# A change to a kernel

A Trainium2 kernel in Tile. Each change is traced through the code before it is run; then its result is given, and at the end why.

## The inputs

From the reference program:

~~~python
kernel_name = 'mk_conv_preact_d2_conv_nhwc768_6fa7ff'
def setup_inputs(seed: int = 0):
    np.random.seed(seed)
    _w = jnp.asarray
    def _rec_inputs():
        import jax
        import jax.numpy as jnp
        _gk = jax.random.key(seed)
        x = -0.0005963 + 1.001 * jax.random.normal(jax.random.fold_in(_gk, 1), (4, 32, 32, 768), jnp.float32)
        return x
    x = _rec_inputs()
    def _L0_conv_setup():
        import jax, jax.numpy as jnp
        import numpy as np
        NUM_HEADS = 12
        def _get_rel_pos(size: int, rel_pos: jnp.ndarray) -> jnp.ndarray:
            coords = jnp.arange(size)[:, None] - jnp.arange(size)[None, :] + (size - 1)
            return rel_pos[coords]
        key = jax.random.key(seed)
        ks = jax.random.split(key, 6)
        C = 768
        hd = C // NUM_HEADS
        H = W = 32
        x = jax.random.normal(ks[0], (4, H, W, C), dtype=jnp.float32)
        Wqkv = jax.random.normal(ks[1], (C, 3 * C), dtype=jnp.float32) * 0.02
        Wproj = jax.random.normal(ks[2], (C, C), dtype=jnp.float32) * 0.02
        bproj = jax.random.normal(ks[3], (C,), dtype=jnp.float32) * 0.02
        rel_pos_h = jax.random.normal(ks[4], (2 * H - 1, hd), dtype=jnp.float32) * 0.02
        rel_pos_w = jax.random.normal(ks[5], (2 * W - 1, hd), dtype=jnp.float32) * 0.02
        return {'x': x, 'Wqkv': Wqkv, 'Wproj': Wproj, 'bproj': bproj, 'rel_pos_h': rel_pos_h, 'rel_pos_w': rel_pos_w}
    _L0_conv_all = _L0_conv_setup()
    _L0_conv_in = {k: v for k, v in _L0_conv_all.items() if k in ('Wqkv', 'Wproj', 'bproj', 'rel_pos_h', 'rel_pos_w', )}
    del _L0_conv_all
    def _L1_conv_setup():
        import jax, jax.numpy as jnp
        import numpy as np
        NUM_HEADS = 12
        def _rel_index(size):
            return jnp.arange(size)[:, None] - jnp.arange(size)[None, :] + (size - 1)
        key = jax.random.key(seed)
        ks = jax.random.split(key, 7)
        B, H, W, C = (192, 14, 14, 768)
        d = C // NUM_HEADS
        L = 2 * 14 - 1
        return {'x': jax.random.normal(ks[0], (B, H, W, C), dtype=jnp.float32), 'qkv_w': jax.random.normal(ks[1], (3 * C, C), dtype=jnp.float32) * 0.02, 'qkv_b': jax.random.normal(ks[2], (3 * C,), dtype=jnp.float32) * 0.02, 'proj_w': jax.random.normal(ks[3], (C, C), dtype=jnp.float32) * 0.02, 'proj_b': jax.random.normal(ks[4], (C,), dtype=jnp.float32) * 0.02, 'rel_pos_h': jax.random.normal(ks[5], (L, d), dtype=jnp.float32) * 0.02, 'rel_pos_w': jax.random.normal(ks[6], (L, d), dtype=jnp.float32) * 0.02}
    _L1_conv_all = _L1_conv_setup()
    _L1_conv_in = {k: v for k, v in _L1_conv_all.items() if k in ('qkv_w', 'qkv_b', 'proj_w', 'proj_b', 'rel_pos_h', 'rel_pos_w', )}
    del _L1_conv_all
    return {
        "x": x,
        "L0_conv_Wqkv": _L0_conv_in["Wqkv"],
        "L0_conv_Wproj": _L0_conv_in["Wproj"],
        "L0_conv_bproj": _L0_conv_in["bproj"],
        "L0_conv_rel_pos_h": _L0_conv_in["rel_pos_h"],
        "L0_conv_rel_pos_w": _L0_conv_in["rel_pos_w"],
        "L1_conv_qkv_w": _L1_conv_in["qkv_w"],
        "L1_conv_qkv_b": _L1_conv_in["qkv_b"],
        "L1_conv_proj_w": _L1_conv_in["proj_w"],
        "L1_conv_proj_b": _L1_conv_in["proj_b"],
        "L1_conv_rel_pos_h": _L1_conv_in["rel_pos_h"],
        "L1_conv_rel_pos_w": _L1_conv_in["rel_pos_w"],
    }
~~~

## The kernel

This version passes the check below.

~~~python
from contextlib import ExitStack
import concourse.bass as bass
import concourse.tile as tile
from concourse import mybir
from concourse._compat import with_exitstack
FP = mybir.dt.float32
AF = mybir.ActivationFunctionType
ALU = mybir.AluOpType
ENGINES = {getattr(mybir.EngineType, e) for e in ("PE", "DVE", "Activation", "Pool", "SP")}
P = 128
B, HW, C = 4, 32, 768
S = HW * HW
NH, D = 12, 64
NC = C // P
NT = S // P
NG, GS = 32, C // 32
EPS = 1e-5
SCALE = D ** -0.5
HALF = 512
LAYERS = 2
NP = NH // 2
FULL = 2 * HW - 1
BIG = 3.0e38
NX, NY = 2 * NC, NC + NC // 2
TOP, LOW = slice(0, D), slice(D, P)
@with_exitstack
def attention_blocks(ctx: ExitStack, tc: tile.TileContext, a: dict, out: bass.AP):
    nc = tc.nc
    PSUM = bass.MemoryType.PSUM
    const = ctx.enter_context(tc.tile_pool(name="const", bufs=1))
    wpool = ctx.enter_context(tc.tile_pool(name="weights", bufs=1))
    wopool = ctx.enter_context(tc.tile_pool(name="wo", bufs=2))
    xpool = ctx.enter_context(tc.tile_pool(name="x", bufs=1))
    apool = ctx.enter_context(tc.tile_pool(name="attn", bufs=6))
    qkpool = ctx.enter_context(tc.tile_pool(name="qk", bufs=2))
    vpool = ctx.enter_context(tc.tile_pool(name="v", bufs=3))
    scpool = ctx.enter_context(tc.tile_pool(name="sc", bufs=6))
    tmppool = ctx.enter_context(tc.tile_pool(name="tmp", bufs=1))
    tbpool = ctx.enter_context(tc.tile_pool(name="tb", bufs=2))
    ptpool = ctx.enter_context(tc.tile_pool(name="pt", bufs=2))
    relpool = ctx.enter_context(tc.tile_pool(name="rel", bufs=2))
    iopool = ctx.enter_context(tc.tile_pool(name="io", bufs=4))
    small = ctx.enter_context(tc.tile_pool(name="small", bufs=4))
    dram = ctx.enter_context(tc.tile_pool(name="scratch", bufs=1, space=bass.MemoryType.DRAM))
    dram2 = ctx.enter_context(tc.tile_pool(name="scratch2", bufs=2, space=bass.MemoryType.DRAM))
    ps_s = ctx.enter_context(tc.tile_pool(name="ps_s", bufs=2, space=PSUM))
    ps_m = ctx.enter_context(tc.tile_pool(name="ps_m", bufs=2, space=PSUM))
    mid = [dram.tile([C, S], FP, tag=f"mid{b}", name=f"mid{b}") for b in range(B)]
    srcs = [[a["x"][b] for b in range(B)], mid]
    dsts = [mid, [out[b] for b in range(B)]]
    images = [(l, b) for l in range(LAYERS) for b in range(B)]
    NI = len(images)
    NPAIR = NI * NP
    w_of, wo_of = {}, {}
    tiles = [xpool.tile([P, HALF], FP, tag=f"x{k}", name=f"x{k}") for k in range(NX + NY)]
    x_of, y_of = {0: tiles[:NX]}, {0: tiles[NX:]}
    def make_room(im):
        x, y = x_of[im - 1], y_of[im - 1]
        x_of[im] = y[NC:] + x[:NC] + y[:3]
        y_of[im] = y[3:NC] + x[NC:]
    def load_x(im, c, i, to=None):
        l, b = images[im]
        to = x_of[im][i * NC + c] if to is None else to
        nc.sync.dma_start(
            out=to, in_=srcs[l][b][c * P : (c + 1) * P, i * HALF : (i + 1) * HALF]
        )
    def load_w(g, which):
        im, pair = divmod(g, NP)
        if which == 2:
            w = wpool.tile([P, NC, 2 * P], FP, tag="wv", name=f"wv_{g}")
            src = a[f"wv{images[im][0]}"][pair // 2]
        else:
            w = wpool.tile([P, NC, P], FP, tag=f"w{which}", name=f"w_{g}_{which}")
            src = a[f"wqk{images[im][0]}"][pair, which]
        w_of[g, which] = w
        nc.sync.dma_start(out=w, in_=src.rearrange("p (c o) -> p c o", c=NC))
    for c in range(NC):
        for i in range(2):
            load_x(0, c, i)
    for which in range(3):
        load_w(0, which)
    tabs = {}
    def load_table(l):
        tabs[l] = const.tile([P, 2, 2 * HW], FP, tag="tab", name=f"tab{l}")
        nc.gpsimd.memset(tabs[l], 0.0)
        for i, ax in enumerate("hw"):
            src = a[f"rel{ax}{l}"]
            nc.sync.dma_start(out=tabs[l][:, i, FULL - src.shape[1] : FULL], in_=src)
    def scale_table(l):
        tab = tabs[l]
        for i, ax in enumerate("hw"):
            n = a[f"rel{ax}{l}"].shape[1]
            if n < FULL:
                nc.gpsimd.tensor_copy(
                    tab[:, i, : FULL - n],
                    tab[:, i, FULL - n : FULL - n + 1].to_broadcast([P, FULL - n]),
                )
        nc.gpsimd.tensor_scalar(tab, tab, 1.0 / SCALE, None, ALU.mult)
        tabs[l] = tab.rearrange("p a r -> p (a r)")
    load_table(0)
    scale_table(0)
    bo = []
    for l in range(LAYERS):
        t = const.tile([P, NC], FP, tag=f"bo{l}", name=f"bo{l}")
        nc.sync.dma_start(out=t, in_=a[f"bo{l}"])
        bo.append(t)
    bqkv = const.tile([P, 3, NP], FP, tag="bqkv", name="bqkv")
    nc.sync.dma_start(out=bqkv, in_=a["bqkv1"].rearrange("p (k n) -> p k n", k=3))
    mv_of = {
        im: const.tile([P, NC, 2], FP, tag=f"mv{im}", name=f"mv_{im}") for im in range(NI)
    }
    half_stats = {}
    def stats(im, c, i, x):
        if i == 0:
            half_stats[im] = small.tile([P, 2, 6], FP, tag="st", name=f"st_{im}_{c}")
        st = half_stats[im]
        nc.vector.bn_stats(st[:, i, :], x)
        if i == 1:
            nc.vector.bn_aggr(mv_of[im][:, c, :], st.rearrange("p i s -> p (i s)"))
    def norm(im):
        per = dram2.tile([C, 2], FP, tag="per", name=f"per_{im}")
        back = dram2.tile([C, 2], FP, tag="back", name=f"back_{im}")
        g = small.tile([NG, 2, GS, 2], FP, tag="g", bufs=1, name=f"g_{im}")
        st = small.tile([NG, 2, 6], FP, tag="gst", bufs=1, name=f"gst_{im}")
        mv = small.tile([NG, 3, 2], FP, tag="gmv", bufs=1, name=f"gmv_{im}")
        nrm = small.tile([P, NC, 2], FP, tag="nrm", bufs=2, name=f"nrm_{im}")
        queue = nc.sync if im else nc.scalar
        def gather():
            queue.dma_start(out=per.rearrange("(c p) s -> p c s", p=P), in_=mv_of[im])
        def by_group():
            queue.dma_start(out=g[:, 0, :, :], in_=per.rearrange("(g k) s -> g k s", k=GS))
        def groups():
            for k in range(2):
                nc.vector.bn_stats(st[:, k, :], g[:, 0, :, k])
                nc.vector.bn_aggr(mv[:, k, :], st[:, k, :])
            nc.vector.tensor_scalar(mv[:, 2, 0:1], mv[:, 0, 1:2], mv[:, 1, 0:1], EPS, ALU.add, ALU.add)
            nc.scalar.activation(mv[:, 2, 1:2], mv[:, 2, 0:1], AF.Sqrt)
        def inverses():
            nc.vector.reciprocal(mv[:, 2, 0:1], mv[:, 2, 1:2])
            for k, x in enumerate((mv[:, 0, 0:1], mv[:, 2, 0:1])):
                nc.vector.tensor_copy(g[:, 1, :, k], x.to_broadcast([NG, GS]))
            queue.dma_start(out=back.rearrange("(g k) s -> g k s", k=GS), in_=g[:, 1, :, :])
        def spread():
            queue.dma_start(out=nrm, in_=back.rearrange("(c p) s -> p c s", p=P))
        def apply(c, i):
            x = x_of[im][i * NC + c]
            (nc.gpsimd if im else nc.vector).tensor_scalar(
                x, x, nrm[:, c, 0:1], nrm[:, c, 1:2], ALU.subtract, ALU.mult
            )
        return {1: gather, 2: by_group, 4: groups, 5: inverses, 7: spread}, apply
    qk_of, v_of, rel_of, t_of = {}, {}, {}, {}
    def plain(g):
        return g % NP == 0 or g == 1
    def add(to, t, x, bias=None):
        if bias is None:
            nc.vector.tensor_tensor(to, t, x, ALU.add)
        else:
            nc.vector.scalar_tensor_tensor(to, t, bias, x, ALU.add, ALU.add)
    def project_in(g, unit):
        im, pair = divmod(g, NP)
        xs, ys = x_of[im], y_of[im]
        if unit == 0:
            for which in range(2):
                tag = "qk"[which]
                qk_of[g, which] = qkpool.tile([P, S], FP, tag=tag, name=f"{tag}_{g}")
        if plain(g):
            which, i = divmod(unit, 2)
            w, x = w_of[g, which], xs[i * NC : (i + 1) * NC]
        else:
            w, x = (
                (w_of[g, 0], xs[:NC]), (w_of[g, 4], ys[NC:]),
                (w_of[g, 3], xs[NC:]), (w_of[g, 1], ys[:NC]),
            )[unit]
        t = ps_m.tile([P, 2, HALF], FP, tag="m", name=f"pj_{g}_{unit}")
        for c in range(len(x)):
            for a in range(2):
                rows = slice(a * D, (a + 1) * D)
                nc.tensor.matmul(
                    t[:, a, :], lhsT=w[rows, c, :], rhs=x[c][rows, :],
                    start=(c == 0), stop=(c == len(x) - 1),
                )
            if c < len(x) - 1:
                yield True
        by = lambda x: x.rearrange("p (m a) -> p a m", a=4)
        t = [by(t[:, a, :]) for a in range(2)]
        q = [by(qk_of[g, 0][:, i * HALF : (i + 1) * HALF]) for i in range(2)]
        k = qk_of[g, 1].rearrange("p (a m) -> p a m", a=4)
        k = [k[:, :, i * P : (i + 1) * P] for i in range(2)]
        bias = [None, None]
        if images[im][0]:
            bias = [bqkv[:, which, pair : pair + 1] for which in range(2)]
        if plain(g):
            to = k[i]
            if which == 0:
                to = qk_of[g, 0][:, i * HALF : (i + 1) * HALF].rearrange("p (m a) -> p m a", a=4)
                t = [x.rearrange("p a m -> p m a") for x in t]
            if images[im][0] == 0:
                nc.scalar.copy(to, t[0])
            else:
                nc.scalar.activation(to, t[0], AF.Identity, bias=bias[which])
            add(to, t[1], to)
        elif unit == 0:
            nc.scalar.copy(k[0], t[0])
            add(q[0], t[1], k[0], bias[0])
        elif unit == 1:
            add(k[0], t[0], k[0])
            add(k[0], t[1], k[0])
        elif unit == 2:
            add(k[1], t[0], k[0])
            add(q[1], t[1], k[1], bias[0])
        else:
            add(k[1], t[0], k[1], bias[1])
            add(k[0], t[0], k[0], bias[1])
            nc.vector.tensor_tensor(k[0], k[0], t[1], ALU.subtract)
        if unit in ((0, 1) if plain(g) else (0, 2)):
            (later if g else mid).append(lambda: positions(g, 1 if unit else 0))
        if g + 1 < NPAIR:
            if unit == (1 if plain(g) else 0):
                later.append(lambda: load_w(g + 1, 0))
            if unit == 3:
                early.append(lambda: load_w(g + 1, 1))
        yield True
    def sum_weights(g):
        w = w_of[g, 0], w_of[g, 1]
        w3 = w_of[g, 3] = wpool.tile([P, NC, P], FP, tag="w3", name=f"w_{g}_3")
        w4 = w_of[g, 4] = wpool.tile([P, NC // 2, P], FP, tag="w4", name=f"w_{g}_4")
        def first():
            nc.scalar.copy(w3[TOP], w[1][LOW])
        def second():
            nc.vector.tensor_tensor(w3[TOP], w3[TOP], w[1][TOP], ALU.add)
            nc.gpsimd.tensor_tensor(w3[LOW], w3[TOP], w[0][TOP], ALU.subtract)
            nc.vector.tensor_tensor(w4[TOP], w3[TOP, :3], w[0][TOP, :3], ALU.subtract)
            nc.vector.tensor_tensor(w4[LOW], w3[TOP, 3:], w[0][TOP, 3:], ALU.subtract)
            nc.gpsimd.tensor_tensor(w3[LOW], w[0][LOW], w3[LOW], ALU.subtract)
            nc.gpsimd.tensor_tensor(w[1][TOP], w[0][TOP], w[1][TOP], ALU.subtract)
        return first, second
    def sum_input(im, n):
        xs, ys = x_of[im], y_of[im]
        if n < NC:
            a, b, y, z = xs[n], xs[NC + n], ys[n], ys[NC + n % 3]
            nc.scalar.copy(y[LOW], b[TOP])
            nc.vector.tensor_tensor(y[TOP], b[LOW], y[LOW], ALU.subtract)
            if n < 3:
                nc.vector.tensor_tensor(z[TOP], y[TOP], a[TOP], ALU.add)
                nc.vector.tensor_tensor(y[LOW], y[TOP], a[TOP], ALU.add)
                nc.vector.tensor_tensor(y[LOW], y[LOW], a[LOW], ALU.subtract)
            else:
                nc.vector.tensor_tensor(z[LOW], y[TOP], a[TOP], ALU.add)
                nc.vector.tensor_tensor(y[LOW], z[LOW], a[LOW], ALU.subtract)
            return
        for c in range(3 * (n - NC), 3 * (n - NC) + 3):
            a, b = xs[c], xs[NC + c]
            (nc.gpsimd if c < 3 else nc.vector).tensor_tensor(b[TOP], b[TOP], a[TOP], ALU.subtract)
    def project_values(g, i):
        im, pair = divmod(g, NP)
        xs, w = x_of[im], w_of[g, 2]
        if i == 0:
            for h in range(2):
                v_of[g + h] = vpool.tile([P, NT, P], FP, tag="v", name=f"v_{g + h}")
        t = ps_m.tile([P, 2, 2, 2 * P], FP, tag="m", name=f"pv_{g}_{i}")
        for k in range(2):
            at = 2 * (i % 2) + k
            for c in range(NC):
                for a in range(2):
                    rows = slice(a * D, (a + 1) * D)
                    nc.tensor.matmul(
                        t[:, a, k, :],
                        lhsT=xs[i // 2 * NC + c][rows, at * P : (at + 1) * P], rhs=w[rows, c, :],
                        start=(c == 0), stop=(c == NC - 1),
                    )
                if c % 2 and (k, c) != (1, NC - 1):
                    yield True
        for h in range(2):
            to = v_of[g + h][:, 2 * i : 2 * i + 2, :]
            cols = slice(h * P, (h + 1) * P)
            part = v_of[g + h][:, 2 * i + 4 : 2 * i + 6, :] if i < 2 and g else to
            if i < 2 or g == 0:
                nc.scalar.copy(part, t[:, 0, :, cols])
            else:
                nc.vector.tensor_tensor(to, t[:, 0, :, cols], to, ALU.add)
            nc.vector.tensor_tensor(to, t[:, 1, :, cols], part, ALU.add)
        if i == 3 and g + 2 < NPAIR:
            later.append(lambda: load_w(g + 2, 2))
        yield True
    def positions(g, i):
        l = images[g // NP][0]
        q = qk_of[g, 0]
        if i == 0:
            t_of[g] = dram2.tile([S, 2 * P], FP, tag="tdr", name=f"tdr_{g}")
            rel_of[g] = relpool.tile([P, 2, 2, NT, HW], FP, tag="rel", name=f"rel_{g}")
        ps = ps_m.tile([P, 2, 4, P], FP, tag="m", name=f"tp_{g}_{i}")
        for j in range(4):
            for h in range(2):
                rows = slice(h * D, (h + 1) * D)
                at = 4 * i + j
                nc.tensor.matmul(
                    ps[:, h, j, :], lhsT=q[rows, at * P : (at + 1) * P], rhs=tabs[l][rows, :],
                    start=True, stop=True,
                )
        t = tmppool.tile([P, 4, 2, P], FP, tag="tmp", name=f"t_{g}_{i}")
        nc.scalar.copy(t, ps.rearrange("p h j r -> p j h r"))
        td = t_of[g]
        nc.scalar.dma_start(
            out=td[i * HALF : (i + 1) * HALF, :].rearrange("(j p) r -> p j r", p=P),
            in_=t.rearrange("p j h r -> p j (h r)"),
        )
        if i == 1:
            later.append(lambda: diagonals(g))
    def diagonals(g):
        td = t_of[g]
        for h in range(2):
            for ax in range(2):
                for y in range(4):
                    at = HW * y * 2 * P + h * P + HW - 1 + 2 * HW * ax - (y if ax == 0 else 0)
                    src = bass.AP(
                        td.tensor, td.offset + at,
                        [[2 * P - ax, HW], [P * 2 * P - (4 if ax == 0 else 0), NT], [1, HW]],
                    )
                    (nc.scalar if h and not g else nc.sync).dma_start(out=rel_of[g][32 * y : 32 * y + 32, h, ax, :, :], in_=src)
    sc_of, st_of, tb_of, pt_of, attn_of = {}, {}, {}, {}, {}
    def biases(g, n):
        rel = rel_of[g]
        for h in range(2):
            sc = scpool.tile([P, HW, HW], FP, tag="sc", name=f"sc_{g}_{n}_{h}")
            sc_of[g, n, h] = sc
            shape = [P, 4, 8, HW]
            nc.gpsimd.tensor_tensor(
                sc.rearrange("p (a k) (u l) -> p a l (k u)", a=4, l=8),
                rel[:, h, 0, n, :].unsqueeze(1).unsqueeze(2).to_broadcast(shape),
                rel[:, h, 1, n, :].rearrange("p (l a) -> p a l", a=4).unsqueeze(3).to_broadcast(shape),
                ALU.add,
            )
    def scores(g, n):
        q, k = qk_of[g, 0], qk_of[g, 1]
        ps = [ps_s.tile([P, S], FP, tag="s", name=f"s_{g}_{n}_{h}") for h in range(2)]
        for i in range(2):
            cols = slice(i * HALF, (i + 1) * HALF)
            for h in range(2):
                rows = slice(h * D, (h + 1) * D)
                nc.tensor.matmul(
                    ps[h][:, cols], lhsT=q[rows, n * P : (n + 1) * P], rhs=k[rows, cols],
                    start=True, stop=True,
                )
        scale = SCALE if g // NP < B else SCALE * SCALE
        st = small.tile([P, 3, 2], FP, tag="sm", name=f"sm_{g}_{n}")
        st_of[g, n] = st
        for h in range(2):
            sc = sc_of[g, n, h].rearrange("p k j -> p (k j)")
            nc.vector.tensor_tensor_reduce(
                out=sc, in0=ps[h], in1=sc, scale=-scale, scalar=BIG, op0=ALU.add, op1=ALU.min,
                accum_out=st[:, 0, h : h + 1],
            )
            nc.scalar.activation(
                sc, sc, AF.Exp, bias=st[:, 0, h : h + 1], scale=-1.0,
                accum_out=st[:, 1, h : h + 1],
            )
    def divide(g, n):
        st = st_of[g, n]
        nc.vector.reciprocal(st[:, 2, :], st[:, 1, :])
        for h in range(2):
            sc = sc_of[g, n, h].rearrange("p k j -> p (k j)")
            nc.gpsimd.tensor_scalar(sc, sc, st[:, 2, h : h + 1], 1.0, ALU.mult, ALU.mult)
    def turn(g, n):
        quarter, j = divmod(n, 2)
        for h in range(2):
            if j == 0:
                tb_of[h] = tbpool.tile([P, HW, 2, HW], FP, tag="tb", name=f"tb_{g}_{n}_{h}")
            tb = tb_of[h]
            nc.vector.transpose(tb[:, :, j, :], sc_of[g, n, h])
            if j == 1:
                td = dram2.tile([P, S * 2], FP, tag=f"td{h}", name=f"td_{g}_{n}_{h}")
                nc.sync.dma_start(out=td, in_=tb.rearrange("p k n i -> p (k n i)"))
                (behind if quarter % 2 else behind2).append(
                    lambda queue=None, h=h, td=td: read_back(g, quarter, h, td, queue)
                )
    def read_back(g, quarter, h, td, queue=None):
        pt = ptpool.tile([P, 4, NT, 2 * HW], FP, tag=f"pt{h}", name=f"pt_{g}_{quarter}_{h}")
        pt_of[g, quarter, h] = pt
        (queue or nc.sync).dma_start(
            out=pt.rearrange("p r k t -> p r (k t)"),
            in_=td.rearrange("(r j) (a t) -> (j a) r t", r=4, a=4),
        )
    def weigh(g, quarters):
        if quarters[0] == 0:
            attn_of[g] = apool.tile([P, S], FP, tag="attn", name=f"attn_{g}")
        n = len(quarters)
        av = ps_m.tile([P, S], FP, tag="m", name=f"av_{g}_{quarters[0]}")[:, : n * 2 * P]
        for at, quarter in enumerate(quarters):
            for k in range(NT):
                for h in range(2):
                    rows = slice(h * D, (h + 1) * D)
                    nc.tensor.matmul(
                        av[rows, at * 2 * P : (at + 1) * 2 * P], lhsT=v_of[g][:, k, rows],
                        rhs=pt_of[g, quarter, h][:, :, k, :], start=(k == 0), stop=(k == NT - 1),
                    )
        at = quarters[0] * 2 * P
        to = attn_of[g][:, at : at + n * 2 * P].rearrange("p (q n r i) -> p q r n i", q=n, n=2, r=4)
        av = av.rearrange("p (q r n i) -> p q r n i", q=n, n=2, r=4)
        im, pair = divmod(g, NP)
        if images[im][0] == 0:
            nc.vector.tensor_copy(to, av)
        else:
            for q in range(n):
                nc.vector.tensor_scalar(to[:, q], av[:, q], bqkv[:, 2, pair : pair + 1], None, ALU.add)
    def cuts(im):
        return [0, NC // 2, NC] if im + 1 < NI else [0, NC // 2, NC - 1, NC]
    parts = [
        (im, p, o, i) for im in range(NI) for p in range(2 if im + 1 < NI else 1)
        for o in range(NC) for i in range(2)
    ]
    place = {part: at for at, part in enumerate(parts)}
    part_of, res_of = {}, {}
    fetched = [0, 0]
    def fetch(upto):
        while fetched[0] <= min(upto, len(parts) - 1):
            im, p, o, i = parts[fetched[0]]
            c0, c1 = cuts(im)[p : p + 2]
            if i == 0:
                w = wopool.tile([P, NC // 2, P], FP, tag="wo", name=f"wo_{im}_{p}_{o}")
                nc.sync.dma_start(
                    out=w[:, : c1 - c0, :],
                    in_=a[f"wo{images[im][0]}"][o][:, c0 * P : c1 * P].rearrange(
                        "p (c o) -> p c o", o=P
                    ),
                )
                for c in range(c0, c1):
                    wo_of[im, o, c] = w[:, c - c0, :]
            fetched[0] += 1
        while fetched[1] <= min(upto, len(parts) - 1):
            im, p, o, i = parts[fetched[1]]
            l, b = images[im]
            if (p, o, i) == (0, 0, 0) and im + 1 < NI:
                part_of[im] = dram2.tile([C, S], FP, tag="part", name=f"part_{im}")
            if im + 1 < NI or 2 * o + i < 4:
                res = iopool.tile([P, HALF], FP, tag="res", name=f"res_{im}_{p}_{o}_{i}")
            else:
                res = (y_of[im][NC:] + x_of[im][:NC])[2 * o + i - 4]
            res_of[im, p, o, i] = res
            src = srcs[l][b] if p == 0 else part_of[im]
            nc.sync.dma_start(out=res, in_=src[o * P : (o + 1) * P, i * HALF : (i + 1) * HALF])
            fetched[1] += 1
    def fetch_last():
        l = images[NI - 1][0]
        src = a[f"wo{l}"].rearrange("o p (c k) -> c p o k", c=NC)
        for c in range(NC // 2, NC):
            w = wpool.tile([P, NC, P], FP, tag=("w0", "w1", "w3")[c - 3], name=f"w_last_{c}")
            nc.sync.dma_start(out=w, in_=src[c])
            for o in range(NC):
                wo_of[NI - 1, o, c] = w[:, o, :]
    def project_out(im, p, o, i):
        l, b = images[im]
        end = im + 1 == NI
        rows = slice(o * P, (o + 1) * P)
        cols = slice(i * HALF, (i + 1) * HALF)
        c0, c1 = cuts(im)[p : p + 2]
        t = ps_m.tile([P, S], FP, tag="m", name=f"o_{im}_{p}_{o}_{i}")[:, :HALF]
        for c in range(c0, c1):
            nc.tensor.matmul(
                t, lhsT=wo_of[im, o, c], rhs=attn_of[im * NP + c][:, cols],
                start=(c == c0), stop=(c == c1 - 1),
            )
            if c < c1 - 1:
                yield True
        to = res_of[im, 0 if end else p, o, i]
        if p == 0:
            res = res_of[im, p, o, i]
            nc.vector.scalar_tensor_tensor(to, t, bo[l][:, o : o + 1], res, ALU.add, ALU.add)
        else:
            nc.vector.tensor_tensor(to, t, to, ALU.add)
        if p == 1 and l + 1 < LAYERS:
            stats(im + B, o, i, to)
        dst = (part_of[im] if p == 0 and not end else dsts[l][b])[rows, cols]
        if not end:
            early.append(lambda: nc.sync.dma_start(out=dst, in_=to))
        elif p == 2:
            nc.sync.dma_start(out=dst, in_=to)
        if i == 1 and (im, p, o, i) in place:
            if end and o > 1:
                fetch(place[im, p, o, i] + 4)
            else:
                later.append(lambda: fetch(place[im, p, o, i] + 4))
        yield True
    early, mid, later, behind, behind2 = [], [], [], [], []
    def run(todo):
        while todo:
            todo.pop(0)()
    def prepare(g):
        todo = [
            (project_in(g, unit), NC // 2 if unit == 1 and not plain(g) else NC)
            for unit in range(4) if g < NPAIR
        ]
        if g % 2:
            return todo + [(project_values(g - 1, i), NC) for i in (2, 3)]
        return todo + [(project_values(g, i), NC) for i in (0, 1) if g < NPAIR]
    def put_out(im, p, groups):
        c0, c1 = cuts(im)[p : p + 2]
        return [(project_out(im, p, at // 2, at % 2), c1 - c0) for at in groups]
    def take(groups, n):
        while groups and n > 0:
            group, count = groups[0]
            if next(group, None) is None:
                groups.pop(0)
            else:
                groups[0] = (group, count - 1)
                n -= 1
        while groups and groups[0][1] == 0:
            for _ in groups.pop(0)[0]:
                pass
    with tc.manual_schedule(engines=ENGINES):
        for c in range(NC):
            for i in range(2):
                stats(0, c, i, x_of[0][i * NC + c])
        stages, apply = norm(0)
        for n in sorted(stages):
            stages[n]()
        for i in range(2):
            for c in range(NC):
                apply(c, i)
        todo = prepare(0)
        take(todo, 2 * NC)
        mid.pop(0)()
        take(todo, NC)
        mid.pop(0)()
        later.pop()()
        take(todo, 2 * NC)
        run(early)
        run(later)
        fetch(3)
        biases(0, 0)
        scores(0, 0)
        divide(0, 0)
        biases(0, 1)
        units = [(g, n) for g in range(NPAIR) for n in range(NT)]
        for at, (g, n) in enumerate(units):
            im, pair = divmod(g, NP)
            end = im + 1 == NI
            if n == 0:
                shares = [6, 6, 0, 6, 12, 6, 0, 12] if g + 1 >= NPAIR or plain(g + 1) else [9, 6, 0, 6, 6, 6, 0, 12]
                ins = (todo if at == 0 else []) + prepare(g + 1)
                if pair < 3:
                    if at == 0:
                        shares = [12, 6, 0, 6, 12, 6, 0, 0]
                    todo = ins + (put_out(im - 1, 1, range(4 * pair, 4 * pair + 4)) if im else [])
                elif pair < NP - 1:
                    todo = ins + put_out(im, 0, range(4 * pair - 12, 4 * pair - 8))
                    if pair == 3 and not end:
                        stages, apply = norm(im + 1)
                else:
                    todo = ins + put_out(im, 0, range(8, 12))
                    if end:
                        fetch_last()
                        todo += put_out(im, 1, range(12)) + put_out(im, 2, range(0, 12, 2))
                        shares = [6, 6, 0, 6, 6, 2, 0, 4]
            if pair == 4 and not end:
                if n == 0:
                    make_room(im + 1)
                for c in range(3 * n - 3, 3 * n) if 1 <= n <= 4 else ():
                    load_x(im + 1, c % NC, c // NC)
            if (im, pair) == (B - 1, 4) and n in (5, 7):
                (load_table if n == 5 else scale_table)(1)
            run(early)
            early, later = later, early
            if im + 1 < B and pair < 3 and n in (5, 7):
                c = 2 * pair + n // 7
                passing = tmppool.tile([P, S], FP, tag="tmp", name=f"x_{im + 1}_{c}")
                for i in range(2):
                    x = passing[:, i * HALF : (i + 1) * HALF]
                    load_x(im + 1, c, i, x)
                    later.append(lambda c=c, i=i, x=x: stats(im + 1, c, i, x))
            if at + 2 < len(units):
                biases(*units[at + 2])
            if at + 1 < len(units):
                scores(*units[at + 1])
            run(behind)
            behind, behind2 = behind2, behind
            if pair == 3 and n in stages and not end:
                stages[n]()
            share = shares[n]
            first = 3 if n == NT - 1 else 2 if end and pair == NP - 1 and n in (3, 4) else 0
            first = min(first, share)
            take(todo, first)
            share -= first
            turn(g, n)
            if at + 1 < len(units):
                divide(*units[at + 1])
            if pair == 4 and n in (6, 7) and not end:
                for c in range(4) if n == 6 else range(4, NX):
                    apply(c % NC, c // NC)
            if g + 2 < NPAIR and not plain(g + 2) and n in (6, 7):
                if n == 6:
                    sums = sum_weights(g + 2)
                sums[n - 6]()
            if pair == NP - 1 and not end:
                sum_input(im + 1, n)
            elif g == 0:
                sum_input(0, n)
            take(todo, share)
            if n == 6:
                weigh(g, (0, 1))
            elif n == 2 and g:
                weigh(g - 1, (2, 3))
        for read in behind:
            read(nc.scalar)
        take(todo, 12)
        for quarter in (2, 3):
            weigh(NPAIR - 1, (quarter,))
        todo = put_out(NI - 1, 2, range(1, 12, 2))
        take(todo, len(todo))
def kernel(
    x, L0_conv_Wqkv, L0_conv_Wproj, L0_conv_bproj, L0_conv_rel_pos_h, L0_conv_rel_pos_w,
    L1_conv_qkv_w, L1_conv_qkv_b, L1_conv_proj_w, L1_conv_proj_b, L1_conv_rel_pos_h,
    L1_conv_rel_pos_w,
):
    import concourse.bacc as bacc
    import numpy as np
    from concourse.bass_utils import run_bass_kernel_spmd
    def by_pair(w):
        w = w.reshape(NC, P, 3, NP, P)[:, :, :2]
        return w.transpose(3, 2, 1, 0, 4).reshape(NP, 2, P, NC * P)
    def by_two(w):
        w = w[:, 2 * C :].reshape(NC, P, NP // 2, 2 * P)
        return w.transpose(2, 1, 0, 3).reshape(NP // 2, P, NC * 2 * P)
    def by_output(w):
        return w.reshape(NC, P, NC, P).transpose(2, 1, 0, 3).reshape(NC, P, NC * P)
    def table(r):
        r = np.asarray(r)[::-1].T
        return np.concatenate([r, r], axis=0)
    arrays = {
        "x": np.asarray(x).reshape(B, S, C).transpose(0, 2, 1),
        "wqk0": by_pair(np.asarray(L0_conv_Wqkv)),
        "wqk1": by_pair(np.asarray(L1_conv_qkv_w).T),
        "wv0": by_two(np.asarray(L0_conv_Wqkv)),
        "wv1": by_two(np.asarray(L1_conv_qkv_w).T),
        "wo0": by_output(np.asarray(L0_conv_Wproj)),
        "wo1": by_output(np.asarray(L1_conv_proj_w).T),
        "bqkv1": np.asarray(L1_conv_qkv_b).reshape(3 * NP, P).T,
        "bo0": np.asarray(L0_conv_bproj).reshape(NC, P).T,
        "bo1": np.asarray(L1_conv_proj_b).reshape(NC, P).T,
        "relh0": table(L0_conv_rel_pos_h),
        "relw0": table(L0_conv_rel_pos_w),
        "relh1": table(L1_conv_rel_pos_h),
        "relw1": table(L1_conv_rel_pos_w),
    }
    arrays = {n: np.ascontiguousarray(v) for n, v in arrays.items()}
    nc = bacc.Bacc("TRN2", target_bir_lowering=False, num_devices=1)
    aps = {n: nc.dram_tensor(f"in_{n}", v.shape, FP, kind="ExternalInput").ap() for n, v in arrays.items()}
    out = nc.dram_tensor("out", (B, C, S), FP, kind="ExternalOutput").ap()
    with tile.TileContext(nc) as tc:
        attention_blocks(tc, aps, out)
    r = run_bass_kernel_spmd(nc, [{f"in_{n}": v for n, v in arrays.items()}], core_ids=[0])
    got = r.results[0]["out"]
    return np.ascontiguousarray(got.transpose(0, 2, 1)).reshape(B, HW, HW, C)
~~~

## The check

Each version is built for the chip and then run in the instruction-level simulator with its race detector on. The run must end, and the outputs must be finite and agree with the reference within bounds. A version can fail by a data race, a semaphore race, a deadlock, NaN or inf, wrong values, a read of memory that it has not written, or a refusal by the build. The simulator fills memory that was never written with NaN and refuses most reads of bytes that still belong to an earlier tile. Tile gives a tile its slot at its first write; tiles of one tag take their slots in the order in which the code first writes them, while other ready work may be reordered; a deadlock over slots is found when the kernel is built.

## Change 1, to the kernel above

~~~diff
--- before.py
+++ after.py
@@ -31,14 +31,13 @@
     wpool = ctx.enter_context(tc.tile_pool(name="weights", bufs=1))
     wopool = ctx.enter_context(tc.tile_pool(name="wo", bufs=2))
     xpool = ctx.enter_context(tc.tile_pool(name="x", bufs=1))
-    apool = ctx.enter_context(tc.tile_pool(name="attn", bufs=6))
+    apool = ctx.enter_context(tc.tile_pool(name="attn", bufs=11))
     qkpool = ctx.enter_context(tc.tile_pool(name="qk", bufs=2))
     vpool = ctx.enter_context(tc.tile_pool(name="v", bufs=3))
     scpool = ctx.enter_context(tc.tile_pool(name="sc", bufs=6))
-    tmppool = ctx.enter_context(tc.tile_pool(name="tmp", bufs=1))
-    tbpool = ctx.enter_context(tc.tile_pool(name="tb", bufs=2))
+    tbpool = ctx.enter_context(tc.tile_pool(name="tb", bufs=3))
     ptpool = ctx.enter_context(tc.tile_pool(name="pt", bufs=2))
-    relpool = ctx.enter_context(tc.tile_pool(name="rel", bufs=2))
+    relpool = ctx.enter_context(tc.tile_pool(name="rel", bufs=3))
     iopool = ctx.enter_context(tc.tile_pool(name="io", bufs=4))
     small = ctx.enter_context(tc.tile_pool(name="small", bufs=4))
     dram = ctx.enter_context(tc.tile_pool(name="scratch", bufs=1, space=bass.MemoryType.DRAM))
@@ -144,7 +143,7 @@
             queue.dma_start(out=nrm, in_=back.rearrange("(c p) s -> p c s", p=P))
         def apply(c, i):
             x = x_of[im][i * NC + c]
-            (nc.gpsimd if im else nc.vector).tensor_scalar(
+            nc.vector.tensor_scalar(
                 x, x, nrm[:, c, 0:1], nrm[:, c, 1:2], ALU.subtract, ALU.mult
             )
         return {1: gather, 2: by_group, 4: groups, 5: inverses, 7: spread}, apply
@@ -181,19 +180,21 @@
                 )
             if c < len(x) - 1:
                 yield True
-        by = lambda x: x.rearrange("p (m a) -> p a m", a=4)
-        t = [by(t[:, a, :]) for a in range(2)]
-        q = [by(qk_of[g, 0][:, i * HALF : (i + 1) * HALF]) for i in range(2)]
+        q = [
+            qk_of[g, 0][:, i * HALF : (i + 1) * HALF].rearrange("p (m a) -> p m a", a=4)
+            for i in range(2)
+        ]
         k = qk_of[g, 1].rearrange("p (a m) -> p a m", a=4)
         k = [k[:, :, i * P : (i + 1) * P] for i in range(2)]
+        u = [t[:, a, :].rearrange("p (m a) -> p m a", a=4) for a in range(2)]
+        t = [x.rearrange("p m a -> p a m") for x in u]
         bias = [None, None]
         if images[im][0]:
             bias = [bqkv[:, which, pair : pair + 1] for which in range(2)]
         if plain(g):
             to = k[i]
             if which == 0:
-                to = qk_of[g, 0][:, i * HALF : (i + 1) * HALF].rearrange("p (m a) -> p m a", a=4)
-                t = [x.rearrange("p a m -> p m a") for x in t]
+                to, t = q[i], u
             if images[im][0] == 0:
                 nc.scalar.copy(to, t[0])
             else:
@@ -201,13 +202,13 @@
             add(to, t[1], to)
         elif unit == 0:
             nc.scalar.copy(k[0], t[0])
-            add(q[0], t[1], k[0], bias[0])
+            add(q[0], u[1], k[0].rearrange("p a m -> p m a"), bias[0])
         elif unit == 1:
             add(k[0], t[0], k[0])
             add(k[0], t[1], k[0])
         elif unit == 2:
             add(k[1], t[0], k[0])
-            add(q[1], t[1], k[1], bias[0])
+            add(q[1], u[1], k[1].rearrange("p a m -> p m a"), bias[0])
         else:
             add(k[1], t[0], k[1], bias[1])
             add(k[0], t[0], k[0], bias[1])
@@ -227,30 +228,37 @@
         def first():
             nc.scalar.copy(w3[TOP], w[1][LOW])
         def second():
-            nc.vector.tensor_tensor(w3[TOP], w3[TOP], w[1][TOP], ALU.add)
+            nc.gpsimd.tensor_tensor(w3[TOP], w3[TOP], w[1][TOP], ALU.add)
             nc.gpsimd.tensor_tensor(w3[LOW], w3[TOP], w[0][TOP], ALU.subtract)
-            nc.vector.tensor_tensor(w4[TOP], w3[TOP, :3], w[0][TOP, :3], ALU.subtract)
-            nc.vector.tensor_tensor(w4[LOW], w3[TOP, 3:], w[0][TOP, 3:], ALU.subtract)
+            nc.scalar.copy(w4[TOP], w3[LOW, :3])
+            nc.scalar.copy(w4[LOW], w3[LOW, 3:])
             nc.gpsimd.tensor_tensor(w3[LOW], w[0][LOW], w3[LOW], ALU.subtract)
             nc.gpsimd.tensor_tensor(w[1][TOP], w[0][TOP], w[1][TOP], ALU.subtract)
         return first, second
     def sum_input(im, n):
         xs, ys = x_of[im], y_of[im]
-        if n < NC:
-            a, b, y, z = xs[n], xs[NC + n], ys[n], ys[NC + n % 3]
+        def of(c):
+            return (xs[c], xs[NC + c], ys[c], ys[NC + c % 3]) if 0 <= c < NC else 4 * [None]
+        a, b, y, z = of(n)
+        if a is not None:
             nc.scalar.copy(y[LOW], b[TOP])
-            nc.vector.tensor_tensor(y[TOP], b[LOW], y[LOW], ALU.subtract)
-            if n < 3:
-                nc.vector.tensor_tensor(z[TOP], y[TOP], a[TOP], ALU.add)
-                nc.vector.tensor_tensor(y[LOW], y[TOP], a[TOP], ALU.add)
-                nc.vector.tensor_tensor(y[LOW], y[LOW], a[LOW], ALU.subtract)
-            else:
-                nc.vector.tensor_tensor(z[LOW], y[TOP], a[TOP], ALU.add)
-                nc.vector.tensor_tensor(y[LOW], z[LOW], a[LOW], ALU.subtract)
-            return
-        for c in range(3 * (n - NC), 3 * (n - NC) + 3):
-            a, b = xs[c], xs[NC + c]
-            (nc.gpsimd if c < 3 else nc.vector).tensor_tensor(b[TOP], b[TOP], a[TOP], ALU.subtract)
+        a, b, y, z = of(n - 1)
+        if a is not None:
+            nc.gpsimd.tensor_tensor(y[TOP], b[LOW], y[LOW], ALU.subtract)
+        a, b, y, z = of(n - 2)
+        if a is not None:
+            half = TOP if n - 2 < 3 else LOW
+            nc.vector.tensor_tensor(z[half], y[TOP], a[TOP], ALU.add)
+            if n - 2 < 3:
+                nc.scalar.copy(y[LOW], z[TOP])
+        a, b, y, z = of(n - 3)
+        if a is not None:
+            nc.vector.tensor_tensor(y[LOW], (y if n - 3 < 3 else z)[LOW], a[LOW], ALU.subtract)
+        for c in range(2 * n - 10, 2 * n - 8) if 5 <= n < NT else ():
+            a, b, y, z = of(c)
+            (nc.vector if n < 7 and c % 2 else nc.gpsimd).tensor_tensor(
+                b[TOP], b[TOP], a[TOP], ALU.subtract
+            )
     def project_values(g, i):
         im, pair = divmod(g, NP)
         xs, w = x_of[im], w_of[g, 2]
@@ -287,7 +295,6 @@
         q = qk_of[g, 0]
         if i == 0:
             t_of[g] = dram2.tile([S, 2 * P], FP, tag="tdr", name=f"tdr_{g}")
-            rel_of[g] = relpool.tile([P, 2, 2, NT, HW], FP, tag="rel", name=f"rel_{g}")
         ps = ps_m.tile([P, 2, 4, P], FP, tag="m", name=f"tp_{g}_{i}")
         for j in range(4):
             for h in range(2):
@@ -297,37 +304,46 @@
                     ps[:, h, j, :], lhsT=q[rows, at * P : (at + 1) * P], rhs=tabs[l][rows, :],
                     start=True, stop=True,
                 )
-        t = tmppool.tile([P, 4, 2, P], FP, tag="tmp", name=f"t_{g}_{i}")
-        nc.scalar.copy(t, ps.rearrange("p h j r -> p j h r"))
         td = t_of[g]
-        nc.scalar.dma_start(
-            out=td[i * HALF : (i + 1) * HALF, :].rearrange("(j p) r -> p j r", p=P),
-            in_=t.rearrange("p j h r -> p j (h r)"),
-        )
+        for k in range(2):
+            t = iopool.tile([P, 2, 2, P], FP, tag="res", name=f"t_{g}_{i}_{k}")
+            nc.scalar.copy(t, ps[:, :, 2 * k : 2 * k + 2, :].rearrange("p h j r -> p j h r"))
+            at = (2 * i + k) * 2 * P
+            nc.scalar.dma_start(
+                out=td[at : at + 2 * P, :].rearrange("(j p) r -> p j r", p=P),
+                in_=t.rearrange("p j h r -> p j (h r)"),
+            )
         if i == 1:
             later.append(lambda: diagonals(g))
     def diagonals(g):
         td = t_of[g]
-        for h in range(2):
-            for ax in range(2):
-                for y in range(4):
-                    at = HW * y * 2 * P + h * P + HW - 1 + 2 * HW * ax - (y if ax == 0 else 0)
-                    src = bass.AP(
-                        td.tensor, td.offset + at,
-                        [[2 * P - ax, HW], [P * 2 * P - (4 if ax == 0 else 0), NT], [1, HW]],
-                    )
-                    (nc.scalar if h and not g else nc.sync).dma_start(out=rel_of[g][32 * y : 32 * y + 32, h, ax, :, :], in_=src)
+        rel_of[g] = []
+        for half in range(2):
+            rel = relpool.tile([P, 2, 2, NT // 2, HW], FP, tag="rel", name=f"rel_{g}_{half}")
+            rel_of[g].append(rel)
+            for h in range(2):
+                for ax in range(2):
+                    for y in range(4):
+                        step = P * 2 * P - (4 if ax == 0 else 0)
+                        at = HW * y * 2 * P + h * P + HW - 1 + 2 * HW * ax - (y if ax == 0 else 0)
+                        src = bass.AP(
+                            td.tensor, td.offset + at + half * (NT // 2) * step,
+                            [[2 * P - ax, HW], [step, NT // 2], [1, HW]],
+                        )
+                        (nc.scalar if h and not g else nc.sync).dma_start(
+                            out=rel[32 * y : 32 * y + 32, h, ax, :, :], in_=src
+                        )
     sc_of, st_of, tb_of, pt_of, attn_of = {}, {}, {}, {}, {}
     def biases(g, n):
-        rel = rel_of[g]
+        rel, m = rel_of[g][n // 4], n % 4
         for h in range(2):
             sc = scpool.tile([P, HW, HW], FP, tag="sc", name=f"sc_{g}_{n}_{h}")
             sc_of[g, n, h] = sc
             shape = [P, 4, 8, HW]
             nc.gpsimd.tensor_tensor(
                 sc.rearrange("p (a k) (u l) -> p a l (k u)", a=4, l=8),
-                rel[:, h, 0, n, :].unsqueeze(1).unsqueeze(2).to_broadcast(shape),
-                rel[:, h, 1, n, :].rearrange("p (l a) -> p a l", a=4).unsqueeze(3).to_broadcast(shape),
+                rel[:, h, 0, m, :].unsqueeze(1).unsqueeze(2).to_broadcast(shape),
+                rel[:, h, 1, m, :].rearrange("p (l a) -> p a l", a=4).unsqueeze(3).to_broadcast(shape),
                 ALU.add,
             )
     def scores(g, n):
@@ -359,7 +375,10 @@
         nc.vector.reciprocal(st[:, 2, :], st[:, 1, :])
         for h in range(2):
             sc = sc_of[g, n, h].rearrange("p k j -> p (k j)")
-            nc.gpsimd.tensor_scalar(sc, sc, st[:, 2, h : h + 1], 1.0, ALU.mult, ALU.mult)
+            if h == 0:
+                nc.gpsimd.tensor_scalar(sc, sc, st[:, 2, h : h + 1], 1.0, ALU.mult, ALU.mult)
+            else:
+                nc.scalar.activation(sc, sc, AF.Copy, scale=st[:, 2, h : h + 1])
     def turn(g, n):
         quarter, j = divmod(n, 2)
         for h in range(2):
@@ -381,8 +400,9 @@
             in_=td.rearrange("(r j) (a t) -> (j a) r t", r=4, a=4),
         )
     def weigh(g, quarters):
-        if quarters[0] == 0:
-            attn_of[g] = apool.tile([P, S], FP, tag="attn", name=f"attn_{g}")
+        half, first = divmod(quarters[0], 2)
+        if first == 0:
+            attn_of[g, half] = apool.tile([P, HALF], FP, tag="attn", name=f"attn_{g}_{half}")
         n = len(quarters)
         av = ps_m.tile([P, S], FP, tag="m", name=f"av_{g}_{quarters[0]}")[:, : n * 2 * P]
         for at, quarter in enumerate(quarters):
@@ -393,8 +413,8 @@
                         av[rows, at * 2 * P : (at + 1) * 2 * P], lhsT=v_of[g][:, k, rows],
                         rhs=pt_of[g, quarter, h][:, :, k, :], start=(k == 0), stop=(k == NT - 1),
                     )
-        at = quarters[0] * 2 * P
-        to = attn_of[g][:, at : at + n * 2 * P].rearrange("p (q n r i) -> p q r n i", q=n, n=2, r=4)
+        at = first * 2 * P
+        to = attn_of[g, half][:, at : at + n * 2 * P].rearrange("p (q n r i) -> p q r n i", q=n, n=2, r=4)
         av = av.rearrange("p (q r n i) -> p q r n i", q=n, n=2, r=4)
         im, pair = divmod(g, NP)
         if images[im][0] == 0:
@@ -456,7 +476,7 @@
         t = ps_m.tile([P, S], FP, tag="m", name=f"o_{im}_{p}_{o}_{i}")[:, :HALF]
         for c in range(c0, c1):
             nc.tensor.matmul(
-                t, lhsT=wo_of[im, o, c], rhs=attn_of[im * NP + c][:, cols],
+                t, lhsT=wo_of[im, o, c], rhs=attn_of[im * NP + c, i],
                 start=(c == c0), stop=(c == c1 - 1),
             )
             if c < c1 - 1:
@@ -477,8 +497,6 @@
         if i == 1 and (im, p, o, i) in place:
             if end and o > 1:
                 fetch(place[im, p, o, i] + 4)
-            else:
-                later.append(lambda: fetch(place[im, p, o, i] + 4))
         yield True
     early, mid, later, behind, behind2 = [], [], [], [], []
     def run(todo):
@@ -525,7 +543,6 @@
         take(todo, 2 * NC)
         run(early)
         run(later)
-        fetch(3)
         biases(0, 0)
         scores(0, 0)
         divide(0, 0)
@@ -560,13 +577,18 @@
                 (load_table if n == 5 else scale_table)(1)
             run(early)
             early, later = later, early
-            if im + 1 < B and pair < 3 and n in (5, 7):
-                c = 2 * pair + n // 7
-                passing = tmppool.tile([P, S], FP, tag="tmp", name=f"x_{im + 1}_{c}")
+            upto = 4 * (pair % 3) + 3
+            if n == 5 and (im, pair) >= (0, 3):
+                fetch(place[((im, 0) if pair >= 3 else (im - 1, 1)) + divmod(upto, 2)])
+            ask = [divmod(g + 3, NP)] if n == 1 else []
+            if im == 0 and pair < 3:
+                ask = [(0, 2 * pair + n // 4)] if n in (1, 4) else []
+            for im2, c in ask if im < B else ():
                 for i in range(2):
-                    x = passing[:, i * HALF : (i + 1) * HALF]
-                    load_x(im + 1, c, i, x)
-                    later.append(lambda c=c, i=i, x=x: stats(im + 1, c, i, x))
+                    if im2 + 1 < B:
+                        x = iopool.tile([P, HALF], FP, tag="res", name=f"x_{im2 + 1}_{c}_{i}")
+                        load_x(im2 + 1, c, i, x)
+                        later.append(lambda im=im2 + 1, c=c, i=i, x=x: stats(im, c, i, x))
             if at + 2 < len(units):
                 biases(*units[at + 2])
             if at + 1 < len(units):
@@ -583,8 +605,8 @@
             turn(g, n)
             if at + 1 < len(units):
                 divide(*units[at + 1])
-            if pair == 4 and n in (6, 7) and not end:
-                for c in range(4) if n == 6 else range(4, NX):
+            if pair == 4 and not end:
+                for c in {2: (0, 1), 4: (2, 3), 6: (4, 5, 6), 7: range(7, NX)}.get(n, ()):
                     apply(c % NC, c // NC)
             if g + 2 < NPAIR and not plain(g + 2) and n in (6, 7):
                 if n == 6:
@@ -592,8 +614,10 @@
                 sums[n - 6]()
             if pair == NP - 1 and not end:
                 sum_input(im + 1, n)
-            elif g == 0:
-                sum_input(0, n)
+            elif g == 0 or pair == 0 and n == 0:
+                sum_input(im, n if g == 0 else NT)
+            elif g == 1 and n == 0:
+                sum_input(0, NT)
             take(todo, share)
             if n == 6:
                 weigh(g, (0, 1))
~~~

### Trace

1. The diff, in order.
 - Pools: `attn` goes from 6 tiles of 4096 B to 11 of 2048 B, `tb` to 3, `rel` to 3 of half size; `tmp` is gone, `io` stays at 4.
 - `apply` moves to VectorE.
 - `project_in` uses new views `u`.
 - `sum_weights` changes engines and fills w4 by copy.
 - `sum_input` becomes a pipeline over n = 0..8, with `b[TOP]` changed at n = 5, 6, 7.
 - `positions` takes its staging tiles from `iopool` tag "res".
 - `diagonals`/`biases` use two half tiles.
 - `divide` puts h = 1 on ScalarE.
 - `weigh`/`project_out` use half tiles of attn.
 - `fetch` moves to n = 5; the statistics tiles also use tag "res".
 - The apply and sum_input calls are moved.

2. Space, per partition: const 1184, weights 16896, wo 3072, x 21·2048 = 43008, attn 22528, qk 16384, v 12288, sc 24576, tb 24576, pt 32768, rel 6144, io 8192, small about 992. The sum is 212608 B against about 208 KiB. The old pools give the same 212608 (attn +2048, tb −8192, rel +2048, tmp +4096). It fits.

3. Views. `q[i]` and `u` are both [p, m, a], and k is permuted to match, with the same elements as before. In `sum_weights`, w3[LOW] holds w3[TOP]−w0[TOP] when both w4 copies read it, and is overwritten afterwards; this equals the old subtraction.

4. Is `activation(sc, sc, AF.Copy, scale=st[...])` legal? The Trainium skill (ScalarE: Activation LUTs) allows scale as a [128,1] pointer operand. The reciprocal is written just before it in `divide`.

5. Rel slots. `diagonals(g+1)` runs at n = 5. By then `biases(g, 6)` has been issued at n = 4, so half 0 of g has no later reader. Live tiles are g half 1 and both halves of g+1: three slots, enough.

6. Attn slots. At pair 2, n = 6 the live halves are 6 of the previous image plus 2+2+1 = 11. The twelfth comes at pair 3, n = 2, after the p = 1 groups ended at pair 2, n = 7. At pair 5, n = 6: 10+1 = 11. In the last image the p = 0 groups take the first 12 steps of pair 5, so their halves are free before quarter 2 of pair 5. No slot wait closes on itself here.

7. `sum_input` timing for g = 0. The list holds 6 left-over steps, then 24 of `project_in(1)`, then `project_values(0, 2)` and `(0, 3)`. With shares [12, 6, 0, 6, 12, 6, 0, 0], steps 36..42, which are `project_values(0, 3)`, fall in `take(todo, share)` at n = 5. `sum_input(0, 5)` stands before that take and runs `for c in range(2 * n - 10, 2 * n - 8)`, c = 0, 1, with `b[TOP] - a[TOP]`. For g = 0 the values code takes `if i < 2 or g == 0: nc.scalar.copy(part, t[:, 0, :, cols])`, without adding the stored share of a. So xs[6] and xs[7] are read already changed, and v rows of tokens 768..1023 for pairs 0 and 1 of image 0 miss a term. The old code changed them at n = 6. This is a value fault if the kernel runs; attention averages over 1024 keys and the residual is about 1, so the output error is roughly 1e-3 and its detection depends on bounds not shown.

8. The same question for g = 5: unit 3 of the plain pair 6 ends in the take at n = 4, before n = 5, so that case is right. `sum_input(im, NT)` at pair 0, n = 0 finishes y[5][LOW] before `take`.

9. Now tag "res", four slots. A middle trip of a pair:
 - n = 0: stores of the previous groups.
 - n = 1: two x tiles.
 - n = 2: `positions(g+1, 0)`, two tiles.
 - n = 3: stats release the x tiles, then `positions(g+1, 1)` takes two.
 - n = 5: `fetch` takes four.
 - n = 7: the four groups read them; their stores are issued at the next n = 0.
 Each tile has its last reader in the code before the slot is wanted. For image 0, pairs 0..2, x tiles also come at n = 4 and are read at n = 6, with no fetch. These close.

10. The last image, im = 7. At g = 45 (pair 3), n = 5, `fetch(place[(7, 0, 1, 1)])` runs. The line `if im + 1 < NI or 2 * o + i < 4` gives (o, i) = (0,0), (0,1), (1,0), (1,1) a tile of `iopool` each: all four slots. When is each last read? `to = res_of[im, 0 if end else p, o, i]` makes p = 0, 1 and 2 accumulate in the same tile, and only `elif p == 2: nc.sync.dma_start(out=dst, in_=to)` stores it. The p = 1 groups are queued at g = 47; the p = 2 groups with i = 0 start in the `take(todo, 12)` after the loop, those with i = 1 later still. So all four slots are held from g = 45, n = 5 to past the loop.

11. Is a "res" tile wanted meanwhile? At g = 46, `prepare(47)` is in the list; pair 5 is not plain, shares[0] = 9, so unit 0 ends at n = 0. It appends `positions(g, 0)` to `later`; the swap makes it run at n = 2. There `t = iopool.tile([P, 2, 2, P], FP, tag="res", ...)` is written by `nc.scalar.copy(t, ...)` and needs a slot. The four holders are released only after p = 1 and p = 2, which come later in the manual order on PE and VectorE.

12. Could the release come first anyway? No. `project_out(7, 2, ...)` needs attn of pair 5, hence scores of g = 47, hence rel_47 from `diagonals(47)`, hence t_47, which is this very copy. The cycle is in the data too. Previously `positions` used the `tmp` pool, so the four residual tiles blocked nobody.

13. Ranking. The slot cycle is certain on every schedule and is found while building, before any value is computed. The value fault of step 7 would be met only in a run. The forecast is a deadlock over the slots of tag "res", at `positions(47, 0)`.

Verdict before the run: it deadlocks (chance of passing: 3 in 100).

### Result

The version deadlocked.

~~~text
DeadlockException: Deadlock detected!
Tile t_47_0_0_24271 (needed by I-24272, InstTensorCopy from kernel.py::310) is waiting for a slot of tag 'res' of pool 'io' (bufs=4); all of that tag's slots are held by res_7_0_0_0_23994, res_7_0_0_1_23996, res_7_0_1_0_23998, res_7_0_1_1_24000.
Tile tp_47_1_24335 (needed by I-24336, InstMatmult from kernel.py::303) is waiting for a slot of tag 'm' of pool 'ps_m' (bufs=2); all of that tag's slots are held by av_45_2_24300, tp_47_0_24262.
If the tiles on a line above must be live at the same time, raise bufs= for their tag or give some of them another tag.
  line 672, in kernel: with tile.TileContext(nc) as tc:
~~~

## Trying a fix

Steps 10 to 12 found it: `res_7_0_0_0` to `res_7_0_1_1` fill tag 'res' while `t_47_0_0` waits; the 'm' line follows. Pair 47 needs staging outside 'res'. Step 7's values fault is separate: `project_values(0, 3)` must be issued before n = 5.

~~~diff
--- before.py
+++ after.py
@@ -307,5 +307,8 @@
         td = t_of[g]
         for k in range(2):
-            t = iopool.tile([P, 2, 2, P], FP, tag="res", name=f"t_{g}_{i}_{k}")
+            if g + 1 < NPAIR:
+                t = iopool.tile([P, 2, 2, P], FP, tag="res", name=f"t_{g}_{i}_{k}")
+            else:
+                t = x_of[g // NP][1 + 2 * i + k].rearrange("p (j h r) -> p j h r", j=2, h=2)
             nc.scalar.copy(t, ps[:, :, 2 * k : 2 * k + 2, :].rearrange("p h j r -> p j h r"))
             at = (2 * i + k) * 2 * P
@@ -557,5 +560,5 @@
                 if pair < 3:
                     if at == 0:
-                        shares = [12, 6, 0, 6, 12, 6, 0, 0]
+                        shares = [12, 6, 0, 6, 18, 0, 0, 0]
                     todo = ins + (put_out(im - 1, 1, range(4 * pair, 4 * pair + 4)) if im else [])
                 elif pair < NP - 1:
~~~

`positions(47, ...)` now writes x_of[7][1] to x_of[7][4], whose last projection reader is unit 0 of pair 47, at g = 46, n = 0. The residuals that reuse them are fetched at g = 46, n = 7, after the staging DMAs. No space is added. The first 42 steps of g = 0 end at n = 4, before `b[TOP]` changes. The risk left is a fault in later scheduling or in the values, which the deadlock hid. Chance of passing: 85 in 100.

The patched version passed the check.

The run confirms that both hunks together build and pass; neither was tested alone, and the patched version was not run on a chip. The patch cures the slot cycle. Pair 47's staging gives up 'res' tiles and waits for the x tiles' earlier readers. "must be issued before n = 5" is too strong: changing `b[TOP]` after that trip's `take`, or at a later n, would also keep the values right.

## Why change 1 failed

A slot is kept until its tile's last access, so when all slots of a tag are held, at least one release must not depend on the tile that waits. The rule fits the message and the check's text. In the first kernel the staging tile came from `tmppool`, apart from the residuals. For the values, an in-place change to an input has to follow every read of the old contents in the code, as it did there at n = 6 and 7.

On a chip. The build stops while the instructions are being ordered, so no program exists and nothing reaches a chip.

The trace in hindsight. The forecast was right, and steps 10 to 12 decided it. Step 5, "`diagonals(g+1)` runs at n = 5", is false: `positions(g+1, 1)` appends it at n = 3 before the swap, so it runs at n = 4, ahead of `biases(g, 6)`. Half 0 is last read by `biases(g, 3)`, issued at n = 1, so three slots still suffice. Step 7, "steps 36..42", is false: the take at n = 5 holds six steps, 37 to 42. Its second fault, `b[TOP]` changed before `project_values(0, 3)`, stands in the code but was never run. The patched version lacks it, since its shares bring those six steps into n = 4. The error size of 1e-3 is a guess, still open.

To carry over. When a tile is moved into a tag that other tiles use, count the slots in every phase, the last one included, where tiles may be held past the loop. Wherever the tag is full, check that at least one slot is released without the new tile.
